# A change to a kernel

A Trainium2 kernel in raw Bass. Each change is traced through the code before it is run; then its result is given, and at the end why.

## The inputs

The reference program's inputs, by name, type and shape:

~~~text
x: int32 [8, 512]
L0_tok_W: float32 [8000, 192]
L0_attn_time_decay: float32 [192]
L0_attn_time_first: float32 [192]
L0_attn_time_mix_k: float32 [1, 1, 192]
L0_attn_time_mix_v: float32 [1, 1, 192]
L0_attn_time_mix_r: float32 [1, 1, 192]
L0_attn_Wk: float32 [192, 192]
L0_attn_Wv: float32 [192, 192]
L0_attn_Wr: float32 [192, 192]
L0_attn_Wo: float32 [192, 192]
L0_ffn_w_router: float32 [4, 192]
L0_ffn_gamma1: float32 [192]
L0_ffn_beta1: float32 [192]
L0_ffn_w1: float32 [1344, 192]
L0_ffn_b1: float32 [1344]
L0_ffn_w2: float32 [384, 960]
L0_ffn_b2: float32 [384]
L1_attn_ln1_w: float32 [192]
L1_attn_ln1_b: float32 [192]
L1_attn_ln2_w: float32 [192]
L1_attn_ln2_b: float32 [192]
L1_attn_in_proj_w: float32 [902, 192]
L1_attn_conv_w: float32 [512, 4]
L1_attn_conv_b: float32 [512]
L1_attn_dt_bias: float32 [6]
L1_attn_A_log: float32 [6]
L1_attn_D_skip: float32 [6]
L1_attn_ssm_norm_w: float32 [384]
L1_attn_out_proj_w: float32 [192, 384]
L1_attn_fc1_w: float32 [768, 192]
L1_attn_fc2_w: float32 [192, 384]
L1_ffn_Wr: float32 [192, 8]
L1_ffn_w1: float32 [8, 192, 768]
L1_ffn_w3: float32 [8, 192, 768]
L1_ffn_w2: float32 [8, 768, 192]
L1_ffn_s1: float32 [192, 768]
L1_ffn_s3: float32 [192, 768]
L1_ffn_s2: float32 [768, 192]
~~~

## The kernel

This version passes the check below. Parts that the changes do not touch are left out, as marked.

~~~python
from contextlib import ExitStack, contextmanager
import concourse.bass as bass
from concourse import mybir
ALU = mybir.AluOpType
ACT = mybir.ActivationFunctionType
F32 = mybir.dt.float32
BF16 = mybir.dt.bfloat16
I32 = mybir.dt.int32
AX_X = mybir.AxisListType.X
P = 128
C = 192
CH = C // 2
B, T = 8, 512
N = B * T
NB = N // P
J = T // P
# ... lines 17 to 56 left out
def setup_constants(kit):
    nc = kit.nc
    sb = tile_maker(nc, kit.ctx)
    kit.h = sb("h", [P, NB, C])
    kit.ident = sb("ident", [P, P])
    kit.ident16 = sb("ident16", [P, P], BF16)
    kit.minus_half = sb("minus_half", [P, 8])
    kit.passed = kit.pool_dma_sem("passed")
    made = kit.sem("const_made")
    with nc.Block() as block:
        @block.gpsimd
        def _(pool):
            pool.memset(kit.ident[:, :], 0.0).then_inc(made, 1)
            pool.memset(kit.ident16[:, :], 0.0).then_inc(made, 1)
            pool.memset(kit.minus_half[:, :], -0.5).then_inc(made, 1)
            pool.wait_ge(made, 3)
            for m in (kit.ident, kit.ident16):
                pool.affine_select(out=m[:, :], in_=m[:, :], compare_op=ALU.not_equal, fill=1.0, base=0,
                                   pattern=[[-1, P]], channel_multiplier=1).then_inc(made, 1)
            pool.wait_ge(made, 5)
def ln_stats(dve, src, stats, mv, var_eps, eps):
# ... lines 78 to 80 left out
    for j in range(J):
        dve.bn_aggr(mv[:, j, :], stats[:, j, :])
    dve.drain()
    return dve.tensor_scalar(var_eps[:, :], mv[:, :, 1], float(eps), None, ALU.add)
def ln_rstd(kit, pool, rstd, var_eps):
    return pool.tensor_tensor(rstd[:, :], var_eps[:, :], kit.minus_half[:, 0:J], ALU.pow)
def ln_apply(dve, out, src, mv, rstd):
    for j in range(J):
        last = dve.tensor_scalar(out[:, j, :], src[:, j, :], mv[:, j, 0:1], rstd[:, j:j + 1],
                                 ALU.subtract, ALU.mult)
    return last
# ... lines 92 to 96 left out
class MoeInputs:
    def __init__(self, sb):
# ... lines 99 to 106 left out
        self.mv = sb("c_mv", [P, J, 2])
# ... lines 108 to 124 left out
def embed_and_route(kit, a, x1, bands, dealt, moe, work, spare):
    nc = kit.nc
    R = B * EXPERTS0
    with kit.phase() as ctx:
        sb, ps = tile_maker(nc, ctx), psum_maker(nc, ctx)
        tokens = sb("tokens", [P, NB], I32)
        tok_f = sb("tok_f", [P, NB])
        in_vocab = sb("in_vocab", [P, NB])
        tok_tmp = sb("tok_tmp", [P, NB])
        row_of = sb("row_of", [P, NB], I32)
        stats = sb("stats", [P, 2, J, 6])
        mv = sb("mv", [P, 2, J, 2])
# ... lines 137 to 152 left out
        first = sb("first", [P, 3])
        mix = sb("mix", [P, 2, 3, 3])
        wm = sb("wm", [P, 3, 3, 2, C])
        wo = sb("wo", [P, 3, C])
        w_router = sb("w_router", [P, 2, EXPERTS0])
        x1T = sb("b_xT", [P, 2, 2, T])
        probs = sb("probs", [P, NB, EXPERTS0])
        peak = sb("peak", [P, NB])
        mass = sb("mass", [P, NB])
        bits = sb("bits", [P, 1], I32)
        cand = sb("b_cand", [P, 3], I32)
        next3 = sb("b_next3", [P, 3], I32)
        three = sb("b_three", [P, QUARTS, 3], I32)
        add = sb("b_add", [P, 1], I32)
        above = sb("b_above", [P, 1])
        reach = sb("b_reach", [P, 3])
        count3 = sb("b_count3", [P, 3])
        count = sb("count", [P, 1])
        room = sb("room", [P, 1])
        ps_w = ps("a_ps_w", [P, BANKS_A, T])
# ... lines 173 to 179 stand in the diff
        taken = qden[:, 1, 0:2 * P].rearrange("p (w t) -> p w t", w=2)
        ones, same, before = (away[:, 0, i * P:(i + 1) * P] for i in range(3))
        repeat = away[0:R, 1, 0:P]
        ps_s = ps_w[:, 0, 0:P]
        ps_b = ps_w[:, 1, 0:2 * J * R].rearrange("p (w j r) -> p w j r", w=2, j=J)
        ps_k = ps_w[:, 2, 0:8]
        ps_same = ps_w[:, 3, 0:P]
        (small_in, w_loaded, rows_ready, folded, zeroed, cleared, var_ready, rstd_ready, xn_ready, w_psum, w_read,
         met, gaps_ready, exps_ready, z_ready, out_psum, h_done, x1_ready, den_ready, logit_psum, logit_read) = kit.sems(
            "a_small_in a_w_loaded a_rows_ready a_folded a_zeroed a_cleared a_var_ready a_rstd_ready a_xn_ready a_w_psum "
            "a_w_read a_met a_gaps_ready a_exps_ready a_z_ready a_out_psum a_h_done a_x1_ready a_den_ready a_logit_psum "
            "a_logit_read")
        three_set, repeat_set, same_psum, same_ready, before_ready, counted, total_ready, ranked, offset_ready = kit.sems(
            "b_three_set b_repeat_set b_same_psum b_same_ready b_before_ready b_counted b_total_ready b_ranked b_offset_ready")
        shifted, exp_ready, probs_ready, score_psum, taken_ready, taken_psum = kit.sems(
            "b_shifted b_exp_ready b_probs_ready b_score_psum b_taken_ready b_taken_psum")
        moe_in, y_var, y_rstd, y_norm, y_scaled = kit.sems("a_moe_in a_y_var a_y_rstd a_y_norm a_y_scaled")
        rows_in = [kit.pool_dma_sem(f"a_rows_in{n}") for n in range(PAIRSEQ)]
        order = front_order()
        place = {key: n for n, key in enumerate(order)}
        block = ctx.enter_context(nc.Block())
        @block.sync
        def _(sp):
# ... lines 203 to 211 left out
            for e in range(E8):
                sp.dma_start(dealt[e * CAP:(e + 1) * CAP, :].rearrange("(p r) c -> p (r c)", p=P), zeros)\
# ... lines 214 to 222 left out
        def _(pool):
            def gather(p):
                for b in range(2 * J * p, 2 * J * (p + 1)):
                    pool.indirect_dma_start(
                        out=kit.h[:, b, :], out_offset=None, in_=a["emb"],
                        in_offset=bass.IndirectOffsetOnAxis(ap=row_of[:, b:b + 1], axis=0)
# ... lines 229 to 269 left out
        def _(dve):
            normed = [0]
            def norm_pair(p, into):
# ... lines 273 to 275 left out
                for u in range(2):
                    s = 2 * p + u
                    ln_stats(dve, kit.h[:, s * J:(s + 1) * J, :], stats[:, u], mv[:, u], var_eps[:, u], 1e-5)\
                        .then_inc(var_ready, 1)
                for u in range(2):
                    s = 2 * p + u
                    dve.wait_ge(rstd_ready, n + u + 1)
                    last = ln_apply(dve, into(u), kit.h[:, s * J:(s + 1) * J, :], mv[:, u], rstd[:, u])
# ... lines 284 to 289 left out
            def norm_sums(p):
                if p == 2:
                    dve.wait_ge(cleared, 16 * E8)
                norm_pair(p, lambda u: x1[:, (2 * p + u) * J:(2 * p + u + 1) * J, :]).then_inc(x1_ready, 1)
# ... lines 294 to 342 left out
            def add_rows(p):
                for u in range(2):
                    s = 2 * p + u
                    blocks = slice(s * J, (s + 1) * J)
                    dve.wait_ge(out_psum, s + 1)
                    dve.tensor_tensor(kit.h[:, blocks, :], kit.h[:, blocks, :], ps_rows[:, u * J:(u + 1) * J, 0:C],
# ... lines 349 to 356 left out
            dve.tensor_scalar(in_vocab[:, :], tok_f[:, :], float(VOCAB), None, ALU.is_lt)
            dve.tensor_scalar(tok_f[:, :], tok_f[:, :], 0.0, float(VOCAB), ALU.max, ALU.min)
            dve.drain()
            dve.tensor_tensor(in_vocab[:, :], in_vocab[:, :], tok_tmp[:, :], ALU.mult)
            dve.tensor_scalar(tok_f[:, :], tok_f[:, :], -float(VOCAB), None, ALU.add)
# ... lines 362 to 364 left out
            dve.tensor_scalar(row_of[:, :], tok_f[:, :], float(VOCAB), None, ALU.add).then_inc(rows_ready, 1)
            dve.memset(zeros, 0.0).then_inc(zeroed, 1)
# ... lines 367 to 383 left out
            for p in range(PAIRSEQ):
# ... lines 385 to 394 left out
                else:
                    ln_stats(dve, x1[:, 0:J, :], moe.stats, moe.mv, moe.var_eps, 1e-6).then_inc(y_var, 1)
                    dve.wait_ge(y_rstd, 1)
                    ln_apply(dve, moe.y[:, :, 0:C], x1[:, 0:J, :], moe.mv, moe.rstd).then_inc(y_norm, 1)
# ... lines 399 to 402 left out
            dve.tensor_copy(repeat.rearrange("p (j r) -> p j r", j=J),
                            kit.ident[0:R, 0:R].unsqueeze(1).broadcast_to([R, J, R])).then_inc(repeat_set, 1)
# ... lines 405 to 433 left out
            def two_bits(q):
                dve.wait_ge(total_ready, q + 1)
                dve.tensor_scalar(reach[:, :], ps_k[:, 4:7], float(CAP0), 0.0, ALU.is_ge, ALU.add, accum_out=above[:, :])
                dve.drain()
                dve.tensor_scalar(add[:, :], above[:, :], float(1 << (TOP_BIT - 1 - 2 * q)), None, ALU.mult)
# ... lines 439 to 452 left out
            dve.tensor_scalar(room[:, :], ps_k[:, 0:1], -1.0, float(CAP0), ALU.mult, ALU.add)
# ... lines 454 to 472 left out
        def _(pe):
# ... lines 474 to 478 left out
            def turned(p):
                pe.wait_ge(xn_ready, p + 1)
                for i in range(3):
                    dst = bank(("x", p, i))
                    for j in range(J):
                        last = pe.transpose(dst[:, j * P:(j + 1) * P], xn[:, j, i * P:(i + 1) * P], kit.ident[:, :])
# ... lines 485 to 534 left out
            def routed(p):
                pe.wait_ge(x1_ready, p + 1)
                for u in range(2):
                    for c in range(2):
                        n, rows = (P, slice(0, P)) if c == 0 else (C - P, slice(P, C))
                        dst = bank(("t", p, u, c))
                        for j in range(J):
                            last = pe.transpose(dst[0:n, j * P:(j + 1) * P], x1[:, (2 * p + u) * J + j, rows], kit.ident[:, :])
# ... lines 543 to 577 left out
            pe.transpose(ps_s, prob_rows[:, :, :, :].rearrange("p j b e -> p (j b e)"), kit.ident[:, :]).then_inc(score_psum, 1)
# ... lines 579 to 587 left out
            for w in range(2):
                last = pe.transpose(ps_b[:, w, :, :].rearrange("p j r -> p (j r)"), taken[:, w, :], kit.ident[:, :])
            last.then_inc(taken_psum, 1)
        @block.scalar
        def _(act):
# ... lines 593 to 595 left out
            def turned(p):
                if p > 1:
                    act.wait_ge(w_psum, place[("r", p - 2, 2)] + 1)
                for i in range(3):
                    act.activation(xT[:, p % 2, i, 1:T + 1], bank(("x", p, i)), ACT.Copy).then_inc(w_read, 1)
            def keys(p, i):
                if p > 0:
                    act.wait_ge(met, p)
                act.activation(kT[:, i, :], bank(("k", p, i)), ACT.Copy).then_inc(w_read, 1)
            def values(p, i):
                if p > 1:
                    act.wait_ge(z_ready, p - 1)
                act.activation(vT[:, p % 2, i, :], bank(("v", p, i)), ACT.Copy).then_inc(w_read, 1)
# ... lines 609 to 625 left out
            def routed(p):
                for u in range(2):
                    if p > 0:
                        act.wait_ge(logit_psum, 2 * (p - 1) + u + 1)
                    for c in range(2):
                        n = P if c == 0 else C - P
                        act.activation(x1T[0:n, u, c, :], bank(("t", p, u, c))[0:n, :], ACT.Copy).then_inc(w_read, 1)
# ... lines 633 to 671 left out
GS = 4 * J
LEAD = GS + 4
# ... lines 674 to 677 left out
def maxima_of(n):
    return [] if n in NO_MAXIMA else [LEAD + BETWEEN + n - sum(m < n for m in NO_MAXIMA)]
# ... lines 680 to 714 left out
def moe_attention_ffn(kit, a, x1, bands, moe, ssm, spread):
    nc = kit.nc
    with kit.phase() as ctx:
        sb, ps = tile_maker(nc, ctx), psum_maker(nc, ctx)
        gamma, beta, w1, w2_mlp, w2_att, b2 = moe.gamma, moe.beta, moe.w1, moe.w2_mlp, moe.w2_att, moe.b2
        stats, mv, var_eps, rstd, y = moe.stats, moe.mv, moe.var_eps, moe.rstd, moe.y
# ... lines 721 to 807 left out
        def _(pool):
            def finish_y(t):
                blocks = slice(t * J, (t + 1) * J)
# ... lines 811 to 818 left out
                for n, (lo, hi) in enumerate(BANDS):
                    pool.tensor_tensor(y[:, :, lo:hi], y[:, :, lo:hi], bc(bands[:, 0, blocks, n], hi - lo), ALU.mult)
                pool.tensor_copy(y[:, :, C], bands[:, 0, blocks, 0]).then_inc(y_ready, 1)
            def finish_h(t):
                blocks = slice(t * J, (t + 1) * J)
                pool.tensor_tensor(kit.h[:, blocks, :], kit.h[:, blocks, :], x1[:, blocks, :], ALU.add)
                pool.wait_ge(o_read, 2 * t + 2)
                for n, (lo, hi) in enumerate(BANDS):
                    pool.tensor_tensor(o[:, :, lo:hi], o[:, :, lo:hi], bc(bands[:, 1, blocks, n], hi - lo), ALU.mult)
                pool.drain()
                pool.tensor_tensor(kit.h[:, blocks, :], kit.h[:, blocks, :], o[:, :, :], ALU.add).then_inc(h_done, 1)
# ... lines 830 to 837 left out
            pool.tensor_tensor(last, last, x1[:, (B - 1) * J:B * J, :], ALU.add).then_inc(x_added, 1)
# ... lines 839 to 841 left out
        def _(dve):
            def norm_stats(t):
                blocks = slice(t * J, (t + 1) * J)
                dve.drain()
                ln_stats(dve, x1[:, blocks, :], stats, mv, var_eps, 1e-6).then_inc(var_ready, 1)
            def norm_apply(t):
                blocks = slice(t * J, (t + 1) * J)
                dve.wait_ge(rstd_ready, t)
                dve.wait_ge(w_psum, filled["y", t - 1, 1])
                ln_apply(dve, y[:, :, 0:C], x1[:, blocks, :], mv, rstd).then_inc(yn_ready, 1)
# ... lines 852 to 907 left out
            def between(t):
                for n in range(LEAD, LEAD + BETWEEN):
                    if n == LEAD + 2:
# ... lines 911 to 965 left out
            for n in range(LEAD + BETWEEN):
# ... lines 967 to 978 left out
            for k in range(2):
                o_copy(B - 1, k)
                two, blocks = slice(2 * k, 2 * k + 2), slice((B - 1) * J + 2 * k, (B - 1) * J + 2 * k + 2)
                for n, (lo, hi) in enumerate(BANDS):
                    dve.tensor_tensor(o[:, two, lo:hi], o[:, two, lo:hi], bc(bands[:, 1, blocks, n], hi - lo), ALU.mult)
# ... lines 984 to 986 left out
                dve.tensor_tensor(kit.h[:, blocks, :], kit.h[:, blocks, :], o[:, two, :], ALU.add)
        @block.tensor
        def _(pe):
# ... lines 990 to 992 left out
            def y_transpose(t, c):
# ... lines 994 to 996 left out
                for j in range(J):
                    last = pe.transpose(bank(key)[0:CH + c, j * P:(j + 1) * P], y[:, j, c * CH:(c + 1) * CH + c],
                                        kit.ident[:, :])
# ... lines 1000 to 1030 left out
            def max_transpose(t, g):
# ... lines 1032 to 1034 left out
                pe.transpose(bank(key)[0:4 * J, 0:P], neg_max[:, 4 * g:4 * g + 4, :], kit.ident[:, :])\
# ... lines 1036 to 1056 left out
            def att_transpose(t, g):
# ... lines 1058 to 1060 left out
                for j in range(J):
                    last = pe.transpose(bank(key)[:, j * P:(j + 1) * P], att[:, u, j * P:(j + 1) * P], kit.ident[:, :])
                last.then_inc(w_psum, 1)
            def xa_transpose(t, c):
# ... lines 1065 to 1067 left out
                for j in range(J):
                    last = pe.transpose(bank(key)[0:CH, j * P:(j + 1) * P], xa[:, j, c * CH:(c + 1) * CH],
                                        kit.ident[:, :])
# ... lines 1071 to 1088 left out
            def between(t):
                first = iter(range(LEAD, LEAD + BETWEEN))
# ... lines 1091 to 1150 left out
            for n in range(LEAD + BETWEEN):
# ... lines 1152 to 1166 left out
        def _(act):
            def y_copy(t, c):
                key = ("y", t, c)
                act.wait_ge(w_psum, filled[key])
                act.activation(yT[0:CH + c, c, :], bank(key)[0:CH + c, :], ACT.Copy).then_inc(w_by_act, 1)
# ... lines 1172 to 1175 left out
            def xa_copy(t, c):
                key = ("xa", t, c)
                act.wait_ge(w_psum, filled[key])
                act.activation(xaT[:, c, :], bank(key)[0:CH, :], ACT.Copy).then_inc(w_by_act, 1)
            def att_copy(t, g):
# ... lines 1181 to 1184 left out
                act.activation(att[:, (t * G3 + g) % 2, :], ps_a[:, :], ACT.Copy).then_inc(a_read, 1)
# ... lines 1186 to 1230 left out
        last, first = t >= 0, t + 1 < B
# ... lines 1232 to 1254 left out
class SsmInputs:
# ... lines 1256 to 1270 left out
    def norm_sums(self, dve, rows):
        for j in range(J):
            dve.bn_stats(self.stats1[:, j, :], rows[:, j, :])
# ... lines 1274 to 1282 left out
    def norm_rows(self, dve, rows, xm):
        for dst, k in ((self.y, 1), (xm, 0)):
            for j in range(J):
                dve.tensor_scalar(dst[:, j, 0:C], rows[:, j, :], self.mv1[:, j, 0:1], self.rstd1[:, k, j:j + 1],
# ... lines 1287 to 1294 left out
def state_space_block(kit, a, ssm):
    nc = kit.nc
    with kit.phase() as ctx:
# ... lines 1298 to 1354 left out
        (loaded, made, sel_ready, tables, picks, a_exp, w_scaled, w_psum, y_psum, c_moved, v1_ready, r1_ready, y_ready, abs_ready, e_ready, u_ready,
# ... lines 1356 to 1386 left out
        def _(pool):
# ... lines 1388 to 1390 left out
            def make():
                pool.memset(ones[:, :], 1.0).then_inc(made, 1)
                pool.memset(after16[:, :, :], 0.0).then_inc(made, 1)
                pool.wait_ge(made, 2)
                pool.affine_select(out=upto[:, :], in_=ones[:, :], compare_op=ALU.is_ge, fill=0.0, base=0,
                                   pattern=[[1, P]], channel_multiplier=-1).then_inc(made, 1)
                pool.affine_select(out=past[:, :], in_=ones[:, :], compare_op=ALU.is_ge, fill=0.0, base=-1,
                                   pattern=[[-1, P]], channel_multiplier=1).then_inc(made, 1)
                pool.affine_select(out=after16[:, :, :], in_=after16[:, :, :], compare_op=ALU.is_ge, fill=LOWEST_LOG,
                                   base=0, pattern=[[0, 4], [1, P]], channel_multiplier=-1).then_inc(made, 1)
# ... lines 1401 to 1421 left out
        def _(dve):
# ... lines 1423 to 1543 left out
            def apply_2(t):
                dve.wait_ge(r2_ready, t + 1)
                ln_apply(dve, y2[:, :, 0:C], x2, mv2, rstd2)
# ... lines 1547 to 1634 left out
        def _(pe):
# ... lines 1636 to 1642 left out
            def turn_rows(k, t, c):
# ... lines 1644 to 1650 left out
                for j in range(J):
                    last = pe.transpose(bank(key)[:, j * P:(j + 1) * P], src[:, j, c * P:(c + 1) * P], kit.ident[:, :])
# ... lines 1653 to 1659 left out
            def projections(*keys):
                for n, key in enumerate(keys):
# ... lines 1662 to 1671 left out
                    else:
                        w, col, rows = weights(key)
                        pe.matmul(bank(key), w[half, 1, col:col + P], rows[half, 1, :], start=True, stop=False)
                for key in keys:
# ... lines 1676 to 1679 left out
                    else:
                        w, col, rows = weights(key)
                        last = pe.matmul(bank(key), w[:, 0, col:col + P], rows[:, 0, :], start=False, stop=True)
                    last.then_inc(w_psum, 1)
            def running_sums(t):
                key = ("sums", t, 0)
                pe.wait_ge(log_ready, t + 1)
                if t == 0:
                    pe.wait_ge(made, 5)
# ... lines 1689 to 1719 left out
            def turn_x(t, j):
# ... lines 1721 to 1724 left out
                for m in range(KD):
                    last = pe.transpose(bank(key)[:, m * P:(m + 1) * P], conv[:, t % 2, m, j * P:(j + 1) * P],
                                        kit.ident[:, :])
                last.then_inc(w_psum, 1)
            def turn_b(t):
                key = ("bt", t, 0)
                free(key)
                for j in range(J):
                    last = pe.transpose(bank(key)[:, j * DS:(j + 1) * DS], conv[0:DS, t % 2, 3, j * P:(j + 1) * P],
                                        kit.ident[0:DS, 0:DS])
# ... lines 1735 to 1777 left out
            def turn_gated(t, j):
# ... lines 1779 to 1782 left out
                for m in range(KD):
                    last = pe.transpose(bank(key)[:, m * P:(m + 1) * P], yy[:, m, j * P:(j + 1) * P], kit.ident[:, :])
# ... lines 1785 to 1850 left out
        def _(act):
# ... lines 1852 to 1857 left out
            def x_copy(t, i):
# ... lines 1859 to 1864 left out
                act.activation(xin[:, m, TAPS - 1:], bank(key), ACT.Copy)
# ... lines 1866 to 1904 left out
            def cb_copy(t):
# ... lines 1906 to 1909 left out
                act.activation(cb[:, :, :].rearrange("p j n -> p (j n)"), bank(key), ACT.Copy).then_inc(by_act["cb"], 1)
            def b_copy(t):
                key = ("bt", t, 0)
                act.wait_ge(w_psum, place[key] + 1)
                act.activation(b_tm[:, :, :].rearrange("p j n -> p (j n)"), bank(key)[:, 0:J * DS], ACT.Copy)\
# ... lines 1915 to 1954 left out
                    for m in range(KD):
                        gate_silu(t, m)
                if t + 2 < B:
                    affine("y", t + 2, 0)
                    affine("y", t + 2, 1)
            act.activation(neg_a[:, :], neg_a[:, :], ACT.Exp).then_inc(a_exp, 1)
            affine("y", 0, 0)
            affine("y", 0, 1)
            act.wait_ge(sel_ready, 1)
            act.activation(unpick[:, :, :], bc(sel[:, :], P), ACT.Copy, scale=-1.0).then_inc(tables, 1)
            act.activation(pick_half[:, :, :], bc(sel[:, :], HP), ACT.Copy).then_inc(tables, 1)
            for t in range(-1, B):
                turn(t)
E8 = 8
INNER = 4 * C
IT = INNER // P
CAP = 1280
SLOTS = E8 * CAP
NOWHERE = float(1 << 20)
LO = P // E8
# ... lines 1975 to 1981 stand in the diff
TILES = E8 * CHUNKS
IP = IT // 2
FR = IT + 2
def past(eng, sem, n):
    if n > 0:
        eng.wait_ge(sem, n)
def experts_tower(kit, a, dealt, out, out_rows):
    nc = kit.nc
    with kit.phase() as ctx:
        sb, ps = tile_maker(nc, ctx), psum_maker(nc, ctx)
        V = [P, NB, E8]
        x1 = sb("e_x1", [P, NB, CX])
        xT = sb("e_xT", [P, B, 2, T])
        wr = sb("wr", [P, 2, E8])
        s13 = sb("e_s13", [P, 3, INNER])
        s2 = sb("e_s2", [P, IT, C])
        stats = sb("e_stats", [P, 2, J, 6])
        mv = sb("e_mv", [P, 2, J, 2])
        var_eps = sb("e_var_eps", [P, 2, J])
        rstd = sb("e_rstd", [P, 2, J])
        gate = sb("e_gate", [P, 2, T])
        f = sb("e_f", [P, FR, T])
        tag = sb("r_tag", [P, NB], I32)
        weight = sb("weight", [P, 2, NB])
        slot = sb("slot", [P, 2, NB], I32)
# ... lines 2007 to 2010 left out
        peak = sb("r_peak", [P, 2, NB])
        mass = sb("r_mass", [P, NB])
        slot_f = sb("slot_f", [P, 2, NB])
        rows = sb("r_rows", [P, 2, P])
# ... lines 2015 to 2020 left out
        before = sb("before", [P, P])
# ... lines 2022 to 2029 left out
        add = sb("r_add", [P, 1], I32)
# ... lines 2031 to 2038 left out
        xe = sb("m_x", [P, 2, CB, CX])
        xeT = sb("m_xT", [P, 2, 2, CT])
        w_of = sb("m_w_of", [P, 2, CB])
        row_of = sb("m_row_of", [P, 2, CB], I32)
# ... lines 2043 to 2047 left out
        ps_t = ps_ts[:, 0, :].rearrange("p (c n) -> p c n", c=2)
# ... lines 2049 to 2052 left out
        fe = f[:, :, :].rearrange("p m n -> p (m n)")[:, 0:2 * IT * CT].rearrange("p (k m n) -> p k m n", k=2, m=IT)
        gate_e = gate[:, :, :].rearrange("p b (k n) -> p b k n", k=2)
        ps_te = ps_ts[:, 0, :].rearrange("p (c n) -> p c n", c=2)
# ... lines 2056 to 2058 left out
        wr_in, s_in, var_ready, rstd_ready, xn_ready, dup_ready, xT_psum, xT_ready, logit_psum = kit.sems(
            "e_wr_in e_s_in e_var_ready e_rstd_ready e_xn_ready e_dup_ready e_xT_psum e_xT_ready e_logit_psum")
        g_psum, g_ready, u_psum, f_ready, o_psum, h_done, out_set = kit.sems(
            "e_g_psum e_g_ready e_u_psum e_f_ready e_o_psum e_h_done e_out_set")
        made, made_f, same_psum, same_ready, before_ready, shifted, exp_ready = kit.sems(
            "r_made r_made_f r_same_psum r_same_ready r_before_ready r_shifted r_exp_ready")
        score_ready, rows_psum, counted, total_ready, more_counted, more_total, slots_ready, slots_psum = kit.sems(
            "r_score_ready r_rows_psum r_counted r_total_ready r_more_counted r_more_total r_slots_ready r_slots_psum")
        slot_ready, w1_ready = kit.sems("r_slot_ready r_w1_ready")
        scattered = kit.pool_dma_sem("s_scattered")
        w_in = [kit.sem(f"m_w_in{u}") for u in range(2)]
        x_in = [kit.sem(f"m_x_in{k}") for k in range(2)]
        stored = kit.pool_dma_sem("m_stored")
        meta_ready, xeT_psum, xeT_ready, ge_psum, ge_ready, ue_psum, fe_ready, oe_psum, oe_ready, oe_free = kit.sems(
            "m_meta_ready m_xT_psum m_xT_ready m_g_psum m_g_ready m_u_psum m_f_ready m_o_psum m_o_ready m_o_free")
        block = ctx.enter_context(nc.Block())
        @block.sync
        def _(sp):
            def load_expert(e):
                for dst, src in ((w13e, a["w13e"]), (w2e, a["w2e"])):
                    sp.dma_start(dst[:, e % 2], src[e]).then_inc(w_in[e % 2], 16)
            sp.dma_start(wr[:, :, :], a["wr"]).then_inc(wr_in, 16)
            for dst, src in ((s13[:, :, :], a["s13"]), (s2[:, :, :], a["s2"])):
                sp.dma_start(dst, src).then_inc(s_in, 16)
# ... lines 2083 to 2089 stand in the diff
                sp.dma_start(out[:, blocks, :], kit.h[:, blocks, :]).then_inc(out_set, 16)
            for n in range(1, TILES):
# ... lines 2092 to 2099 stand in the diff
        @block.gpsimd
        def _(pool):
            def root(s):
                pool.wait_ge(var_ready, s + 1)
                past(pool, xn_ready, s - 1)
                ln_rstd(kit, pool, rstd[:, s % 2, :], var_eps[:, s % 2, :]).then_inc(rstd_ready, 1)
            root(0)
            pool.memset(hotT[:, :], 0.0).then_inc(made, 1)
            for e in range(E8):
                pool.memset(order[:, e:e + 1], float(E8 - e))
            root(1)
            pool.wait_ge(made, 1)
            pool.affine_select(out=hotT[:, :].rearrange("e (b f) -> e b f", f=E8),
                               in_=hotT[:, :].rearrange("e (b f) -> e b f", f=E8), compare_op=ALU.not_equal,
                               fill=1.0, base=0, pattern=[[0, LO], [-1, E8]], channel_multiplier=1)
            pool.memset(ones[:, :], 1.0)
            pool.iota(first_i[:, :], pattern=[[0, 1]], base=-1, channel_multiplier=CAP).then_inc(made, 1)
            root(2)
            for q in range(QUARTS):
                for n in range(3):
                    last = pool.memset(three[:, q, n:n + 1], (n + 1) << (TOP_BIT - 1 - 2 * q))
                if q == 7:
                    root(3)
            last.then_inc(made, 1)
            root(4)
# ... lines 2125 to 2131 stand in the diff
                               pattern=[[1, P]], channel_multiplier=-1).then_inc(before_ready, 1)
            root(7)
            pool.wait_ge(made, 5)
            pool.wait_ge(dup_ready, B)
            pool.wait_ge(slot_ready, 1)
# ... lines 2137 to 2158 stand in the diff
                if n + 1 < TILES:
                    meta(n + 1)
                if n == 0:
                    pool.wait_ge(out_set, B * 16)
                pool.wait_ge(meta_ready, n + 1)
                pool.wait_ge(oe_ready, n + 1)
                kit.apart(pool)
                for r in range(CB):
                    pool.indirect_dma_start(
                        out=out_rows, out_offset=bass.IndirectOffsetOnAxis(ap=row_of[:, n % 2, r:r + 1], axis=0),
                        in_=o[:, n % 2, r, :], in_offset=None, bounds_check=N - 1, oob_is_err=False,
                        compute_op=ALU.add).then_inc(stored, 16)
                pool.wait_ge(stored, (n + 1) * CB * 16)
                pool.sem_inc(oe_free, 1)
        @block.vector
        def _(dve):
            def norm_stats(s):
                dve.drain()
                ln_stats(dve, kit.h[:, s * J:(s + 1) * J, :], stats[:, s % 2], mv[:, s % 2], var_eps[:, s % 2], 1e-5)\
# ... lines 2178 to 2184 stand in the diff
                dve.wait_ge(g_ready, q + 1)
                dve.wait_ge(u_psum, q + 1)
                if m >= 2:
                    past(dve, o_psum, s)
                dve.tensor_tensor(f[:, q % FR, :], ps_u[:, q % 2, :], gate[:, q % 2, :], ALU.mult).then_inc(f_ready, 1)
            def residual(s):
                dve.wait_ge(o_psum, s + 1)
                blocks = slice(s * J, (s + 1) * J)
                dve.tensor_tensor(kit.h[:, blocks, :], kit.h[:, blocks, :], rows_of(ps_o)[:, :, 0:C], ALU.add)\
                   .then_inc(h_done, 1)
            norm_stats(0)
            norm_stats(1)
            norm_apply(0)
            for s in range(1, B):
                if s + 1 < B:
                    norm_stats(s + 1)
                norm_apply(s)
                hidden(s - 1)
                if s == 2:
                    dve.wait_ge(made, 2)
# ... lines 2205 to 2230 left out
                dve.tensor_reduce(mass[:, :], mark8[:, :, :], AX_X, ALU.max)
                dve.drain()
                dve.tensor_tensor(hot[k][:, :, :], mark8[:, :, :], bc(mass[:, :], E8), ALU.is_equal)
                dve.drain()
            dve.wait_ge(made, 3)
            best(0, probs)
            dve.scalar_tensor_tensor(out=probs2[:, :, :], in0=hot[0][:, :, :], scalar=-4.0, in1=probs[:, :, :],
                                     op0=ALU.mult, op1=ALU.add)
            residual(0)
            dve.drain()
            best(1, probs2)
            hidden(8)
            dve.tensor_tensor(mass[:, :], peak[:, 0, :], peak[:, 1, :], ALU.add)
            dve.drain()
            dve.tensor_scalar(mass[:, :], mass[:, :], 1e-9, None, ALU.max)
            dve.drain()
            dve.reciprocal(mass[:, :], mass[:, :])
            dve.drain()
            dve.tensor_tensor(weight[:, :, :], peak[:, :, :], mass[:, :].unsqueeze(1).broadcast_to([P, 2, NB]), ALU.mult)
            dve.drain()
# ... lines 2251 to 2257 stand in the diff
            dve.drain()
            dve.scalar_tensor_tensor(out=score[:, :, :], in0=rank8[:, :, :], scalar=-1.0, in1=score[:, :, :],
                                     op0=ALU.add, op1=ALU.add).then_inc(score_ready, 1)
            dve.memset(bits[:, :], 0)
            dve.tensor_copy(cand[:, :], three[:, 0, :])
            dve.wait_ge(rows_psum, 1)
            dve.tensor_copy(rows[:, :, :], ps_r)
            dve.drain()
            flat = rows[:, :, :].rearrange("p a b -> p (a b)")
            mark_flat = mark[:, :, :].rearrange("p a b -> p (a b)")
            def count_three(q):
                for n in range(3):
                    last = dve.tensor_scalar(mark3[:, n, :], flat, cand[:, n:n + 1].bitcast(F32), 0.0, ALU.is_ge, ALU.add,
                                             accum_out=count3[:, n:n + 1])
                last.then_inc(counted, 1)
                if q + 1 < QUARTS:
                    dve.tensor_tensor(next3[:, :], three[:, q + 1, :], bits[:, :].broadcast_to([P, 3]), ALU.bitwise_or)
            def two_bits(q):
                dve.wait_ge(total_ready, q + 1)
                dve.tensor_scalar(reach[:, :], ps_k[:, 4:7], float(CAP), 0.0, ALU.is_ge, ALU.add, accum_out=above[:, :])
                dve.drain()
                dve.tensor_scalar(add[:, :], above[:, :], float(1 << (TOP_BIT - 1 - 2 * q)), None, ALU.mult)
# ... lines 2280 to 2305 left out
            dve.tensor_scalar(tie[:, :, :], rows[:, :, :], kth, None, ALU.is_equal)
# ... lines 2307 to 2309 left out
            dve.tensor_scalar(room[:, :], ps_k[:, 1:2], -1.0, float(CAP), ALU.mult, ALU.add)
# ... lines 2311 to 2344 left out
                dve.wait_ge(ue_psum, q + 1)
                dve.tensor_tensor(fe[:, n % 2, 2 * i:2 * i + 2, :], ps_ue[i], gate_e[:, q % 2], ALU.mult)\
                   .then_inc(fe_ready, 1)
            def weighted(n):
                dve.wait_ge(oe_psum, n + 1)
                dve.wait_ge(meta_ready, n + 1)
                past(dve, oe_free, n - 1)
                for r in range(CB):
                    last = dve.tensor_scalar(o[:, n % 2, r, :], ps_oe[:, r, 0:C], w_of[:, n % 2, r:r + 1], None,
                                             ALU.mult)
                last.then_inc(oe_ready, 1)
            for n in range(TILES):
                for i in range(IP):
                    times_gate(n, i)
                if n > 0:
                    weighted(n - 1)
            weighted(TILES - 1)
        @block.tensor
        def _(pe):
            def turned(s, half):
                pe.wait_ge(dup_ready, s + 1)
# ... lines 2366 to 2373 stand in the diff
                for j in range(J):
                    n, here = (s * J + j) * E8, slice(j * P, (j + 1) * P)
                    pe.matmul(ps_l[:, n:n + E8], xT[:, s, 0, here], wr[:, 0, :], start=True, stop=False)
                    last = pe.matmul(ps_l[:, n:n + E8], xT[:, s, 1, here], wr[:, 1, :], start=False, stop=True)
                last.then_inc(logit_psum, 1)
            def main(q):
                s, here = q // IT, slice(q % IT * P, (q % IT + 1) * P)
                past(pe, g_ready, q - 1)
                pe.matmul(ps_g[:, q % 2, :], s13[:, 0, here], xT[:, s, 0, :], start=True, stop=False)
                past(pe, f_ready, q - 1)
                pe.matmul(ps_u[:, q % 2, :], s13[:, 1, here], xT[:, s, 0, :], start=True, stop=False)
            def rest(q):
                s, here = q // IT, slice(q % IT * P, (q % IT + 1) * P)
                pe.matmul(ps_g[:, q % 2, :], s13[0:HALF, 2, here], xT[0:HALF, s, 1, :], start=False, stop=True)\
                  .then_inc(g_psum, 1)
                pe.matmul(ps_u[:, q % 2, :], s13[HALF:P, 2, here], xT[HALF:P, s, 1, :], start=False, stop=True)\
                  .then_inc(u_psum, 1)
            def pair(q):
                main(q)
                rest(q)
# ... lines 2394 to 2451 left out
            for hi in range(2):
                last = pe.transpose(ps_r[:, hi, :], score[:, hi * LO:(hi + 1) * LO, :].rearrange("p b e -> p (b e)"),
                                    kit.ident[:, :])
# ... lines 2455 to 2469 left out
                output(2, j)
                total(11 + j)
            pair(20)
            pe.wait_ge(before_ready, 1)
            offsets(1)
            pair(21)
            offsets(2)
            pair(22)
            pe.wait_ge(slots_ready, 1)
            for hi in range(2):
                last = pe.transpose(ps_r[:, hi, :], rank[:, hi, :], kit.ident[:, :])
            last.then_inc(slots_psum, 1)
            pair(23)
            for q in range(24, B * IT):
                if q % 2 == 0:
                    pair(q)
                else:
                    pair_from_rest(q)
                if q % IT == 1:
                    outputs_free(q // IT - 1)
# ... lines 2490 to 2500 stand in the diff
            def row_halves(n):
                u, b = n // CHUNKS % 2, n % 2
                if n % CHUNKS == 0:
                    pe.wait_ge(w_in[u], (n // CHUNKS // 2 + 1) * 32)
                pe.wait_ge(xeT_ready, n + 1)
                past(pe, ge_ready, n * IP)
                past(pe, fe_ready, n * IP)
                for m in range(IT):
                    i, k = m // 2, m % 2
                    pe.matmul(ps_ge[i][:, k, :], w13e[0:HALF, u, 2, part(m)], xeT[0:HALF, b, 1, :],
                              start=k == 0, stop=False, skip_group_check=True)
                    pe.matmul(ps_ue[i][:, k, :], w13e[HALF:P, u, 2, part(m)], xeT[HALF:P, b, 1, :],
                              start=k == 0, stop=False, skip_group_check=True)
            def whole_rows(n, i):
                u, b = n // CHUNKS % 2, n % 2
                for dst, w, done in ((ps_ge[i], 0, ge_psum), (ps_ue[i], 1, ue_psum)):
                    for k in range(2):
                        last = pe.matmul(dst[:, k, :], w13e[:, u, w, part(2 * i + k)], xeT[:, b, 0, :], start=False,
                                         stop=k == 1, skip_group_check=True)
                    last.then_inc(done, 1)
# ... lines 2521 to 2525 left out
                    for m in range(IT):
                        last = pe.matmul(ps_oe[:, r, 0:C], fe[:, b, m, r * P:(r + 1) * P], w2e[:, u, m, :],
                                         start=m == 0, stop=m == IT - 1)
                last.then_inc(oe_psum, 1)
            turned_rows(0)
            outputs_free(B - 1)
            for j in range(J):
                output(B - 1, j)
            pe.wait_ge(h_done, B)
            for n in range(TILES):
                row_halves(n)
                for i in range(IP):
                    whole_rows(n, i)
                if n + 1 < TILES:
                    turned_rows(n + 1)
                if n > 0:
                    outputs(n - 1)
            outputs(TILES - 1)
        @block.scalar
        def _(act):
# ... lines 2546 to 2552 stand in the diff
            def gated(q):
                act.wait_ge(g_psum, q + 1)
                past(act, f_ready, q - 1)
                act.activation(gate[:, q % 2, :], ps_g[:, q % 2, :], ACT.Silu).then_inc(g_ready, 1)
            widened(0)
            x_copy(0, 0)
            x_copy(0, 1)
            for q in range(7):
                widened(q + 1)
                x_copy(q + 1, 0)
                gated(q)
                x_copy(q + 1, 1)
            gated(7)
            act.wait_ge(shifted, 1)
            act.activation(probs[:, :, :], probs[:, :, :], ACT.Exp).then_inc(exp_ready, 1)
            for q in range(8, B * IT):
                gated(q)
            def rows_copy(n):
                act.wait_ge(xeT_psum, n + 1)
                act.activation(xeT[:, n % 2], ps_te, ACT.Copy).then_inc(xeT_ready, 1)
            def gated_pair(n, i):
                q = n * IP + i
                act.wait_ge(ge_psum, q + 1)
                if q < 2:
                    act.wait_ge(f_ready, B * IT)
                past(act, fe_ready, q - 1)
                act.activation(gate_e[:, q % 2], ps_ge[i], ACT.Silu).then_inc(ge_ready, 1)
            rows_copy(0)
            for n in range(TILES):
                for i in range(IP):
                    gated_pair(n, i)
                if n + 1 < TILES:
                    rows_copy(n + 1)
def store_output(kit, out):
    nc = kit.nc
    stored = kit.sem("stored")
    with nc.Block() as block:
        @block.sync
        def _(sp):
            sp.dma_start(out, kit.h[:, :, :]).then_inc(stored, 16)
            sp.wait_ge(stored, 16)
# ... lines 2594 to 2600 stand in the diff
        setup_constants(kit)
        if PHASES > 1:
            ssm = SsmInputs(tile_maker(nc, ctx))
            with ExitStack() as layer:
                sb = tile_maker(nc, layer)
                x1 = sb("x1", [P, NB, C])
                bands = sb("bands", [P, 2, NB, EXPERTS0])
                moe = MoeInputs(sb)
                embed_and_route(kit, a, x1, bands, dealt, moe, ssm.xm, ssm.w_in)
                moe_attention_ffn(kit, a, x1, bands, moe, ssm, spread)
        if PHASES > 2:
            state_space_block(kit, a, ssm)
        if PHASES > 3:
            experts_tower(kit, a, dealt, out, out_rows)
        else:
            store_output(kit, out)
def lay_out(i):
    import numpy as np
    def rows(w):
        w = np.asarray(w)
        return np.ascontiguousarray(w.reshape(2, CH, w.shape[1]).transpose(1, 0, 2))
# ... lines 2622 to 2631 left out
    w1 = np.zeros((CH + 1, 2, MLP + 3 * C), np.float32)
    w1[0:CH] = rows(np.asarray(i["L0_ffn_w1"]).T)
# ... lines 2634 to 2638 left out
    return {
        "x": np.ascontiguousarray(np.asarray(i["x"]).reshape(NB, P).T),
        "emb": np.concatenate([i["L0_tok_W"], np.zeros((1, C), np.float32)]),
# ... lines 2642 to 2646 left out
        "w_router": np.concatenate([np.asarray(i["L0_ffn_w_router"]).T, np.zeros((2 * P - C, EXPERTS0), np.float32)])
# ... lines 2648 to 2665 left out
        "wr": np.concatenate([i["L1_ffn_Wr"], np.zeros((2 * P - C, E8), np.float32)]).reshape(2, P, E8).transpose(1, 0, 2),
# ... lines 2667 to 2672 left out
def kernel(**inputs):
# ... lines 2674 to 2678 left out
    aps = {n[3:]: nc.dram_tensor(n, v.shape, mybir.dt.from_np(v.dtype), kind="ExternalInput").ap()
           for n, v in arrays.items()}
    out = nc.dram_tensor("out", (N, C), F32, kind="ExternalOutput").ap()
# ... lines 2682 to 2684 left out
~~~

## The check

Each version is built for the chip and then run in the instruction-level simulator with its race detector on. The run must end, and the outputs must be finite and agree with the reference within bounds. A version can fail by a data race, a semaphore race, a deadlock, NaN or inf, wrong values, a read of memory that it has not written, or a refusal by the build. The simulator fills memory that was never written with NaN and refuses most reads of bytes that still belong to an earlier tile.

## Change 1, to the kernel above

~~~diff
--- before.py
+++ after.py
@@ -173,7 +173,7 @@
         ps_o = ps("a_ps_o", [P, 4, T])
         w_raw = vT[:, :, :, :].rearrange("p u i t -> p (u i t)")[:, 0:9 * C].rearrange("p (g o n) -> p g o n", g=3, o=3)
         prob_rows = fresh[:, 0, 0:J * B * EXPERTS0].rearrange("p (j b e) -> p j b e", j=J, b=B)
-        zeros = x1[:, :, :].rearrange("p b c -> p (b c)")[:, NB * C - CAP * CX // P:]
+        zeros = x1[:, :, :].rearrange("p b c -> p (b c)")[:, NB * C - CAP * CD // P:]
         ps_rows = ps_o[:, :, :].rearrange("p a (b n) -> p (a b) n", b=2)
         score, mark, tie, tie_rank = (pnum[:, 0, i * P:(i + 1) * P] for i in range(4))
         mark3 = pnum[:, 1, 0:3 * P].rearrange("p (n t) -> p n t", n=3)
@@ -1975,7 +1975,9 @@
 HALF = P // 2
 CW = C + HALF
 HIDDEN_AT = {0: 10, 1: 11, 2: 12, 3: 13, 7: 14, 8: 15, 9: 16, 10: 17, 11: 18, 12: 19}
-CX = CW + 2
+TAGS = 2
+CD = TAGS + C
+CX = TAGS + CW
 CB = 2
 CT = CB * P
 CHUNKS = CAP // CT
@@ -2083,7 +2085,11 @@
             for e in range(2):
                 load_expert(e)
             sp.wait_ge(scattered, 2 * NB * 16)
-            sp.dma_start(xe[:, 0], dealt[0:CT, :].rearrange("(b p) c -> p b c", p=P)).then_inc(x_in[0], 16)
+            def load_rows(n):
+                rows = dealt[n * CT:(n + 1) * CT, :].rearrange("(b p) c -> p b c", p=P)
+                sp.dma_start(xe[:, n % 2, :, 0:CD], rows).then_inc(x_in[n % 2], 16)
+                sp.dma_start(xe[:, n % 2, :, CD:CX], rows[:, :, TAGS + P:CD]).then_inc(x_in[n % 2], 16)
+            load_rows(0)
             for s in range(B):
                 blocks = slice(s * J, (s + 1) * J)
                 sp.wait_ge(h_done, s + 1)
@@ -2092,8 +2098,7 @@
                 e, k = n // CHUNKS, n % CHUNKS
                 past(sp, xeT_psum, n - 1)
                 past(sp, meta_ready, n - 1)
-                sp.dma_start(xe[:, n % 2], dealt[n * CT:(n + 1) * CT, :].rearrange("(b p) c -> p b c", p=P))\
-                  .then_inc(x_in[n % 2], 16)
+                load_rows(n)
                 if k == 1 and 1 <= e < E8 - 1:
                     sp.wait_ge(oe_psum, e * CHUNKS)
                     load_expert(e + 1)
@@ -2125,7 +2130,7 @@
             pool.iota(tag[:, :], pattern=[[-P, NB]], base=N, channel_multiplier=-1).then_inc(made, 1)
             root(5)
             pool.wait_ge(made, 4)
-            pool.tensor_copy(x1[:, :, CW + 1], tag[:, :]).then_inc(made, 1)
+            pool.tensor_copy(x1[:, :, 1], tag[:, :]).then_inc(made, 1)
             root(6)
             pool.wait_ge(same_ready, 1)
             pool.affine_select(out=before[:, :], in_=same[:, :], compare_op=ALU.is_gt, fill=0.0, base=0,
@@ -2137,22 +2142,22 @@
             kit.apart(pool)
             for k in range(2):
                 if k == 1:
-                    pool.tensor_copy(x1[:, :, CW], weight[:, 1, :]).then_inc(w1_ready, 1)
+                    pool.tensor_copy(x1[:, :, 0], weight[:, 1, :]).then_inc(w1_ready, 1)
                     pool.wait_ge(w1_ready, 1)
                     kit.apart(pool)
                 for b in range(NB):
                     pool.indirect_dma_start(
                         out=dealt, out_offset=bass.IndirectOffsetOnAxis(ap=slot[:, k, b:b + 1], axis=0),
-                        in_=x1[:, b, :], in_offset=None, bounds_check=SLOTS - 1, oob_is_err=False
+                        in_=x1[:, b, 0:CD], in_offset=None, bounds_check=SLOTS - 1, oob_is_err=False
                     ).then_inc(scattered, 16)
-                    if (b + 1) % (NB // 2) == 0:
+                    if (b + 1) % 8 == 0:
                         pool.wait_ge(scattered, (k * NB + b + 1) * 16)
             pool.wait_ge(scattered, 2 * NB * 16)
             def meta(n):
-                pool.wait_ge(x_in[n % 2], (n // 2 + 1) * 16)
+                pool.wait_ge(x_in[n % 2], (n // 2 + 1) * 32)
                 past(pool, oe_ready, n - 1)
-                pool.tensor_copy(w_of[:, n % 2, :], xe[:, n % 2, :, CW])
-                pool.tensor_scalar(row_of[:, n % 2, :], xe[:, n % 2, :, CW + 1], -1.0, float(N), ALU.mult, ALU.add)\
+                pool.tensor_copy(w_of[:, n % 2, :], xe[:, n % 2, :, 0])
+                pool.tensor_scalar(row_of[:, n % 2, :], xe[:, n % 2, :, 1], -1.0, float(N), ALU.mult, ALU.add)\
                     .then_inc(meta_ready, 1)
             meta(0)
             for n in range(TILES):
@@ -2178,7 +2183,7 @@
                     .then_inc(var_ready, 1)
             def norm_apply(s):
                 dve.wait_ge(rstd_ready, s + 1)
-                ln_apply(dve, x1[:, s * J:(s + 1) * J, 0:C], kit.h[:, s * J:(s + 1) * J, :], mv[:, s % 2],
+                ln_apply(dve, x1[:, s * J:(s + 1) * J, TAGS:CD], kit.h[:, s * J:(s + 1) * J, :], mv[:, s % 2],
                          rstd[:, s % 2]).then_inc(xn_ready, 1)
             def hidden(q):
                 s, m = q // IT, q % IT
@@ -2251,7 +2256,7 @@
             dve.tensor_tensor(score[:, :, :], hot[0][:, :, :], bc(weight[:, 0, :], E8), ALU.mult)
             dve.tensor_tensor(mark8[:, :, :], hot[1][:, :, :], bc(weight[:, 1, :], E8), ALU.mult)
             dve.tensor_tensor(rank8[:, :, :], hot[0][:, :, :], hot[1][:, :, :], ALU.add)
-            dve.tensor_copy(x1[:, :, CW], weight[:, 0, :])
+            dve.tensor_copy(x1[:, :, 0], weight[:, 0, :])
             hidden(9)
             dve.drain()
             dve.tensor_tensor(score[:, :, :], score[:, :, :], mark8[:, :, :], ALU.add)
@@ -2366,8 +2371,8 @@
                 past(pe, xT_ready, 2 * s + half)
                 for r in range(2):
                     b = s * J + half * 2 + r
-                    pe.transpose(ps_t[:, 0, r * P:(r + 1) * P], x1[:, b, 0:P], kit.ident[:, :])
-                    last = pe.transpose(ps_t[:, 1, r * P:(r + 1) * P], x1[:, b, P:CW], kit.ident[:, :])
+                    pe.transpose(ps_t[:, 0, r * P:(r + 1) * P], x1[:, b, TAGS:TAGS + P], kit.ident[:, :])
+                    last = pe.transpose(ps_t[:, 1, r * P:(r + 1) * P], x1[:, b, TAGS + P:CX], kit.ident[:, :])
                 last.then_inc(xT_psum, 1)
             def router(s):
                 pe.wait_ge(xT_ready, 2 * s + 2)
@@ -2490,11 +2495,11 @@
                     for j in range(J):
                         output(q // IT - 1, j)
             def turned_rows(n):
-                pe.wait_ge(x_in[n % 2], (n // 2 + 1) * 16)
+                pe.wait_ge(x_in[n % 2], (n // 2 + 1) * 32)
                 past(pe, xeT_ready, n)
                 for r in range(CB):
-                    pe.transpose(ps_te[:, 0, r * P:(r + 1) * P], xe[:, n % 2, r, 0:P], kit.ident[:, :])
-                    last = pe.transpose(ps_te[:, 1, r * P:(r + 1) * P], xe[:, n % 2, r, P:CW], kit.ident[:, :])
+                    pe.transpose(ps_te[:, 0, r * P:(r + 1) * P], xe[:, n % 2, r, TAGS:TAGS + P], kit.ident[:, :])
+                    last = pe.transpose(ps_te[:, 1, r * P:(r + 1) * P], xe[:, n % 2, r, TAGS + P:CX], kit.ident[:, :])
                 last.then_inc(xeT_psum, 1)
             def part(m):
                 return slice(m * P, (m + 1) * P)
@@ -2546,7 +2551,7 @@
             def widened(s):
                 blocks = slice(s * J, (s + 1) * J)
                 act.wait_ge(xn_ready, s + 1)
-                act.activation(x1[:, blocks, C:CW], x1[:, blocks, P:C], ACT.Copy).then_inc(dup_ready, 1)
+                act.activation(x1[:, blocks, CD:CX], x1[:, blocks, TAGS + P:CD], ACT.Copy).then_inc(dup_ready, 1)
             def x_copy(s, half):
                 act.wait_ge(xT_psum, 2 * s + half + 1)
                 act.activation(xT[:, s, :, half * 2 * P:(half + 1) * 2 * P], ps_t, ACT.Copy).then_inc(xT_ready, 1)
@@ -2594,7 +2599,7 @@
 PHASES = 4
 def lm_tower(nc, a, out_rows):
     out = out_rows.rearrange("(b p) c -> p b c", p=P)
-    dealt = nc.dram_tensor("dealt", (SLOTS, CX), F32, kind="Internal").ap()
+    dealt = nc.dram_tensor("dealt", (SLOTS, CD), F32, kind="Internal").ap()
     spread = nc.dram_tensor("spread", (G3, P, 3, T), BF16, kind="Internal").ap()
     with ExitStack() as ctx:
         kit = Kit(nc, ctx)
~~~

### Trace

1. The hunks in order.
 - `zeros` now starts at `NB * C - CAP * CD // P` within the first phase's `x1`.
 - Constants: `TAGS = 2`, `CD = TAGS + C` = 194, `CX = TAGS + CW` = 258.
 - Sync: `load_rows(n)` issues two DMAs into `xe[:, n % 2]`, each adding 16 to `x_in[n % 2]`; it is called for tile 0 and inside the loop over n.
 - Pool: the tag moves to column 1 and the second weight to column 0; the scatter source is `x1[:, b, 0:CD]`; the wait comes every 8 blocks; `meta` waits for multiples of 32 and reads columns 0 and 1.
 - Vector: `norm_apply` writes columns `TAGS:CD`; the first weight goes to column 0.
 - Tensor: both transposes of `x1` and both of `xe` shift by 2; `turned_rows` waits for multiples of 32.
 - Scalar: `widened` copies `TAGS + P:CD` to `CD:CX`.
 - `dealt` becomes (SLOTS, 194).

2. Widths. C = 192, HALF = 64, CW = 256, so CX was 258 and is still 258. The tiles `e_x1` and `m_x` keep their sizes, and no space sum is needed. The new row holds weight at 0, tag at 1, features at 2..193 and the copy at 194..257. `TAGS:TAGS + P` is 2..129, 128 wide. `TAGS + P:CX` is 130..257, 128 wide: 64 last features and 64 copies. `CD:CX` and `TAGS + P:CD` are both 64 wide. `CX` is defined after `CW` and `CD` after `C`; the earlier function reads `CD` only when called. Start bytes 8 and 520 are multiples of 4, which meets the Trainium skill's SBUF page on operand alignment.

3. Does the zeroing fill the smaller `dealt`? One expert's slice is 1280 rows of 194. Under `"(p r) c -> p (r c)"` each partition takes 10 rows, 1940 elements. `zeros` runs from 6144 - 1940 = 4204 to 6144, also 1940. All eight slices together cover every byte of `dealt`, so unfilled slots read as zero rather than NaN.

4. Could `zeros` be overwritten early by x1 rows? Pair p writes blocks 8p to 8p + 7. Pairs 0 and 1 end at column 16 * 192 = 3072, below 4204. Pair 2 is guarded by `dve.wait_ge(cleared, 16 * E8)`. The region that is no longer zeroed, 3564 to 4203, is written by pair 2 itself before it is read as x1.

5. Who writes the bytes scattered by `x1[:, b, 0:CD]`? Columns 2..193 come from `ln_apply` with `xn_ready`; the pool waits `dup_ready, B`, and Scalar reaches that only after `act.wait_ge(xn_ready, s + 1)` for all eight. Column 1 comes from `pool.tensor_copy(x1[:, :, 1], tag[:, :])`, the fifth increment of `made`, covered by `pool.wait_ge(made, 5)`. Column 0 comes from the DVE copy, issued ahead of the `score_ready` work; `pool.wait_ge(slot_ready, 1)` is the same guard as for the old column. The increment of `slot_ready` is in lines left out. Between the copy and it stands a printed `dve.drain()`, which follows `hidden(9)`.

6. Does column 0 or 1 collide with concurrent readers? PE reads 2..257, Scalar writes 194..257 and reads 130..193, and DVE writes 2..193. None touches 0 or 1, so the moved columns remain disjoint exactly as bytes.

7. The second weight: at k = 1 the pool rewrites column 0. With k = 0 the waits come at b = 7, 15, 23 and 31, with values 128, 256, 384 and 512. The last equals 32 scatters times 16, so all sources have been read before the overwrite. `w1_ready` is then waited. For k = 1 the values are 640, 768, 896 and 1024, the last matching `2 * NB * 16`. Each wait counts everything issued by then, so none can block and none can be met by a subset. Source rows and destination rows are both 194 elements.

8. Can 32 on `x_in` be reached with one DMA incomplete? For tile 0 two DMAs give at most 32, and both must finish. The DMA page warns of shared semaphores when a later DMA fills the count. The next user of `x_in[0]` is tile 2; SP first executes `past(sp, xeT_psum, 1)` and `past(sp, meta_ready, 1)`. Those increments follow the PE and pool waits for 32. Only then can tile 2 push towards 64. Middle tile 20: waits of 352, issue gated by 19 of each, so tile 18's waits of 320 are already past. Last tile 39: slot 1, 20 uses, 640; the waits ask (19 + 1) * 32 = 640. Both printed readers, `meta` and `turned_rows`, carry the new factor.

9. Do the two loads overlap each other or old contents? Destinations are columns 0..193 and 194..257 of the same buffer, disjoint. The sources only read `dealt`, after `sp.wait_ge(scattered, 2 * NB * 16)`. Tile n overwrites tile n - 2, whose transposes incremented `xeT_psum` to n - 1 and whose metadata reads incremented `meta_ready` to n - 1; SP waits on both. Tile 1 overwrites a never-used half.

10. Is the load legal? The SBUF side steps partitions only in dim 0, then 258 for two blocks, then unit step for 194 or 64 elements. The DRAM side is [194,128], [128*194,2], [1,194 or 64]. Descriptors are 256 per DMA plus completions, far below the DMA page's 65,535 limit per engine. The local name `rows` in `load_rows` does not alter the tower's tile of that name.

11. Values. Tile rows 0..127 of `xeT` are features 0..127; block 1 has features 128..191 in its lower half and their repeat above, as `row_halves` uses with `HALF:P`. `meta` takes weight from 0, and tag t from 1, giving row N - t. An empty slot has tag 0, giving N, which `bounds_check=N - 1` drops. The tag pattern `base=N` less row index inverts properly.

12. Remaining places. PSUM targets and their waits are unchanged. The smaller scatter batches only add waits of the pool on its own DMAs; no instruction needed for those DMAs lies behind them on the pool. Left-out lines of the tower could name the old columns, but all printed users of `x1`, `xe` and `dealt` have moved consistently.

13. Forecast: a pass. The riskiest new access is the second DMA sharing `x_in[n % 2]`, whose bytes the PE transposes; `turned_rows` with `(n // 2 + 1) * 32` closes it, together with `past(sp, xeT_psum, n - 1)` and `past(sp, meta_ready, n - 1)`. What remains open is only an unseen use of the old layout.

Verdict before the run: it passes the check (chance of passing: 91 in 100).

### Result

The version passed the check.

## Why change 1 passed

A near version deadlocked:

~~~text
DeadlockException: Deadlock detected!
simulate(): machine quiescent with 25 timeline(s) still parked — deadlock:
  core 0 I-1982: parked on SemWait { wait: SyncWait { sync_type: semaphore, id: 162, ant_name: Some("c_mxT_ready"), wait_mode: sem_ge_imm, wait_value: Some(1), wait_reg: None }, receive_overhead_ns: 0 }
  core 0 I-2407: parked on SemWait { wait: SyncWait { sync_type: semaphore, id: 151, ant_name: Some("c_var_ready"), wait_mode: sem_ge_imm, wait_value: Some(2), wait_reg: None }, receive_overhead_ns: 35 }
[cut]
~~~

From that version to this one (the hunks that bear on the fault; 5 others are left out):

~~~diff
--- before.py
+++ after.py
@@ -1976,7 +1976,7 @@
 CW = C + HALF
 HIDDEN_AT = {0: 10, 1: 11, 2: 12, 3: 13, 7: 14, 8: 15, 9: 16, 10: 17, 11: 18, 12: 19}
-LEAD = 2
-CD = LEAD + C
-CX = LEAD + CW
+TAGS = 2
+CD = TAGS + C
+CX = TAGS + CW
 CB = 2
 CT = CB * P
~~~

The place that could most easily have broken lies outside the tower: a new module-level constant can rebind one that another phase reads. The kernel already has `LEAD = GS + 4`, which is 20 since `GS = 4 * J` and J = 4. `moe_attention_ffn` reads it in `range(LEAD, LEAD + BETWEEN)`, `if n == LEAD + 2:` and `range(LEAD + BETWEEN)`, and `maxima_of` reads it too.

The near version wrote `LEAD = 2` further down the same module. Python looks up a global when the function runs, and the kernel is built after the whole module is loaded, so those loops saw 2 instead of 20. The deciding rule comes from the code's language, not from a skill page. The message fits: of the 25 parked timelines, the two printed wait on `c_mxT_ready` and `c_var_ready`, at 1 and 2. `c_var_ready` is likely the `var_ready` of that phase's `norm_stats`. Which increments went missing is not shown, because the schedule code is partly left out.

The line that keeps this version right is `TAGS = 2`. The shown hunk changes only that name and its uses, with the same values: CD = 194, CX = 258. The layout itself holds because both `meta` and `turned_rows` wait for `(n // 2 + 1) * 32`, and `load_rows` for tile n comes after `past(sp, xeT_psum, n - 1)` and `past(sp, meta_ready, n - 1)`.

On a chip. No chip run of this version is shown, and a pass in the simulator leaves that open.

The trace in hindsight. The forecast was right. Steps 8 and 9 decided it: both readers of `x_in` wait for the two loads, and the reuse of each half of `xe` is gated. Steps 3 and 4 rightly closed the smaller `zeros`. 

The trace did not test the new module names against the rest of the module: step 2 checked only that they are defined in time, and step 10 only the local `rows`. That is the risk the near version met. Step 5 rested on left-out lines for the increment of `slot_ready`, and step 12 left open an unseen use of the old columns. The pass settles both for the simulator.

To carry over. When a change adds a module-level constant to a kernel with several phases, search the whole module for that name: a later assignment silently changes every earlier function that reads it at build time, and the failure can appear in a phase that the change does not touch.
